# Rebalanced software pipeline across batches: product schedule, degree and z placement, layer-norm tail, and a kept copy of x

A Trainium2 kernel in raw Bass, reviewed for correctness before it was run.

## The reference

~~~python
import numpy as np
import jax
import jax.numpy as jnp
def _softmax(x, axis=-1):
    return jax.nn.softmax(x, axis=axis)
def _gelu(x):
    return jax.nn.gelu(x, approximate=True)
def _silu(x):
    return jax.nn.silu(x)
def _sigmoid(x):
    return jax.nn.sigmoid(x)
def _layernorm(x, axis=-1, eps=1e-05):
    m = jnp.mean(x, axis=axis, keepdims=True)
    v = jnp.var(x, axis=axis, keepdims=True)
    return (x - m) / jnp.sqrt(v + eps)
def _scatter_add(tgt, idx, src, axis=0):
    return tgt.at[idx].add(src)
def _segment_sum(src, seg, n):
    return jax.ops.segment_sum(src, seg, n)
kernel_name = 'mk_adj_resnorm_d1_adj_r2_8ff179'
def setup_inputs(seed: int=0):
    np.random.seed(seed)
    _w = jnp.asarray
    def _rec_inputs():
        import jax
        import jax.numpy as jnp
        _gk = jax.random.key(seed)
        x = -0.000929 + 1 * jax.random.normal(jax.random.fold_in(_gk, 1), (8, 2048, 64), jnp.float32)
        _w = (1.0 + jnp.arange(2048, dtype=jnp.float32)) ** (-0.5)
        _w = _w / _w.mean()
        _pij = jnp.clip(0.00390625 * _w[:, None] * _w[None, :], 0.0, 1.0)
        _a = jax.random.uniform(jax.random.fold_in(_gk, 2), (8, 2048, 2048)) < _pij
        _a = jnp.logical_or(_a, jnp.eye(2048, dtype=bool))
        _af = _a.astype(jnp.float32)
        _af = _af * jax.random.uniform(jax.random.fold_in(_gk, 3), (8, 2048, 2048), jnp.float32, 0.05, 1)
        adj = _af
        return (x, adj)
    x, adj = _rec_inputs()
    def _L0_gnn_setup():
        import jax, jax.numpy as jnp
        import numpy as np
        B, N, C, R = (4, 2048, 64, 16)
        EPS = 1e-12
        key = jax.random.key(seed)
        k_x, k_w, k_u = jax.random.split(key, 3)
        x = jax.random.normal(k_x, (B, N, C), dtype=jnp.float32)
        W = jax.random.uniform(k_w, (B, N, N), dtype=jnp.float32)
        U = 0.01 * jax.random.normal(k_u, (N, R), dtype=jnp.float32)
        w_scale = jnp.asarray(1.0, dtype=jnp.float32)
        return {'x': x, 'W': W, 'U': U, 'w_scale': w_scale}
    _L0_gnn_all = _L0_gnn_setup()
    _L0_gnn_in = {k: v for k, v in _L0_gnn_all.items() if k in ('U', 'w_scale')}
    del _L0_gnn_all
    return {'x': x, 'adj': adj, 'L0_gnn_U': _L0_gnn_in['U'], 'L0_gnn_w_scale': _L0_gnn_in['w_scale']}
def reference(x, adj, L0_gnn_U, L0_gnn_w_scale):
    import jax
    import jax.numpy as jnp
    def _L0_gnn_ref(x, W, U, w_scale):
        import jax, jax.numpy as jnp
        import numpy as np
        B, N, C, R = (4, 2048, 64, 16)
        EPS = 1e-12
        Ws = 0.5 * (W + jnp.swapaxes(W, -1, -2))
        A = jax.nn.sigmoid(U @ U.T)
        K = Ws * A[None, :, :]
        deg = jnp.maximum(K.sum(axis=-1), EPS)
        d = jax.lax.rsqrt(deg)
        K = K * d[:, :, None] * d[:, None, :]
        return w_scale * jnp.einsum('bnm,bmc->bnc', K, x)
    x = _layernorm(x + _L0_gnn_ref(x, adj, L0_gnn_U, L0_gnn_w_scale), axis=-1)
    return x
_drawn_inputs = setup_inputs
def setup_inputs(seed=0):
    import zlib
    import numpy as np
    out = dict(_drawn_inputs(seed))
    spreads = {}
    factors = {'L0_gnn_U': 64.0}
    for name, (base, spread) in spreads.items():
        noise = np.random.default_rng([zlib.crc32(name.encode()), seed]).standard_normal(out[name].shape)
        drawn = base * np.exp(spread * noise) if base else spread * noise
        out[name] = jnp.asarray(drawn.astype(out[name].dtype))
    for name, factor in factors.items():
        out[name] = (out[name] * factor).astype(out[name].dtype)
    return out
~~~

## The kernel before

This version passed the check below.

~~~python
from contextlib import ExitStack
import numpy as np
import concourse.bass as bass
from concourse import mybir
ALU = mybir.AluOpType
ACT = mybir.ActivationFunctionType
F32 = mybir.dt.float32
F32R = mybir.dt.float32r
AX_X = mybir.AxisListType.X
P = 128
G = 4
UW = G * P
DEG_EPS = 1e-12
LN_EPS = 1e-5
STEPS = [(1, 0), (1, 1), (0, 0), (2, 0), (3, 1), (3, 0), (2, 1), (3, 2), (2, 2), (3, 3)]
HALF0_STEP = 6
LOADS = [u for i, j in STEPS for u in (((i, j), (j, i)) if i != j else ((i, j),))]
PAIRS = [((1, 0), (0, 1)), ((0, 0), (1, 1)), ((0, 2), (0, 3)), ((1, 2), (1, 3)),
         ((2, 0), (3, 1)), ((3, 0), (2, 1)), ((3, 2), (2, 3)), ((2, 2), (3, 3))]
PAIR_OF = {u: q for q, pair in enumerate(PAIRS) for u in pair}
def lower_width(step, r):
    i, j = STEPS[step]
    return UW if i != j else P * (r + 1)
def upper_rows(step):
    return G if STEPS[step][0] != STEPS[step][1] else G - 1
LOWER = [(s, r) for s in range(len(STEPS)) for r in range(G)]
UPPER = [(s, r) for s in range(len(STEPS)) for r in range(upper_rows(s))]
NL, NU, NQ = len(LOWER), len(UPPER), len(PAIRS)
UPPERS_TO = [sum(upper_rows(t) for t in range(s + 1)) for s in range(len(STEPS))]
A_AT = [sum(lower_width(*g) for g in LOWER[:n]) for n in range(NL + 1)]
CARRIED = range(4, NQ)
CARRIED_PARTS = [4, 4, 3, 3, 2]
OWN_PARTS = {8: 4, 9: 4, 10: 8}
YT_STEP = 5
Y_COPY_STEP = 4
def kernel_body(nc, x, adj, u, w_scale, out):
    B, N, C = x.shape
    R = u.shape[1]
    NC = N // P
    NU_SIDE = N // UW
    assert N == NU_SIDE * UW and 2 * C == P and 4 * R <= P and NU_SIDE == 4
    with ExitStack() as ctx:
        def sb(name, shape, dt=F32, scope=ctx):
            return scope.enter_context(nc.sbuf_tensor(name, shape, dt))
        def sem(name):
            return ctx.enter_context(nc.semaphore(name))
        with ExitStack() as early:
            ut_a = sb("ut_a", [P, N], F32R, early)
            ut_b = sb("ut_b", [P, N], F32R, early)
            stack_a = sb("stack_a", [P, NC, P], F32, early)
            stack_b = sb("stack_b", [P, NC, P], F32, early)
        place = [(2, 2), (3, 3), (3, 2), (2, 3)]
        place += [n for n in LOADS if n not in place]
        K = {n: sb(f"k_{n[0]}{n[1]}", [P, G, UW]) for n in place}
        A = sb("gate", [P, A_AT[NL]])
        xt = sb("xt", [P, NC, C])
        z = sb("z", [P, NC, C])
        h = sb("h", [P, NC, C])
        y_sb = sb("y_sb", [P, 2, UW])
        ident = sb("ident", [P, P])
        deg_parts = sb("deg_parts", [P, NC, 5])
        deg = sb("deg", [P, NC])
        d = sb("d", [P, NC])
        f = sb("f", [P, NC])
        minus_half = sb("minus_half", [P, NC])
        mean = sb("mean", [P, NC])
        var = sb("var", [P, NC])
        rstd = sb("rstd", [P, NC])
        ws = sb("ws", [P, 1])
        u_sb = h[:, :, :].rearrange("p n c -> p (n c)")[:, 0:NC * R].rearrange("p (n r) -> p n r", n=NC)
        tw = ctx.enter_context(nc.psum_tensor("tw", [P, 2, UW], F32))
        kt = ctx.enter_context(nc.psum_tensor("kt", [P, 2, UW], F32))
        yp = ctx.enter_context(nc.psum_tensor("yp", [P, 2, UW], F32))
        yt = ctx.enter_context(nc.psum_tensor("yt", [P, 2, UW], F32))
        loaded = {n: sem(f"loaded_{n[0]}{n[1]}") for n in LOADS}
        u_loaded, ws_loaded, x_loaded, out_stored = sem("u_loaded"), sem("ws_loaded"), sem("x_loaded"), sem("out_stored")
        const_ready, ident_ready = sem("const_ready"), sem("ident_ready")
        high_ready, stack_ready = sem("high_ready"), sem("stack_ready")
        ut_done, ut_copied = sem("ut_done"), sem("ut_copied")
        uu_done, gate_ready = sem("uu_done"), sem("gate_ready")
        tw_done, sum_done, lower_done = sem("tw_done"), sem("sum_done"), sem("lower_done")
        kt_done, upper_done = sem("kt_done"), sem("upper_done")
        deg_summed, deg_ready, d_ready, z_ready = sem("deg_summed"), sem("deg_ready"), sem("d_ready"), sem("z_ready")
        prod_done, y_copied, yt_done = sem("prod_done"), sem("y_copied"), sem("yt_done")
        f_ready, y_scaled, h_ready = sem("f_ready"), sem("y_scaled"), sem("h_ready")
        h_summed, mean_ready, centered, squared = sem("h_summed"), sem("mean_ready"), sem("centered"), sem("squared")
        sq_summed, var_ready, rstd_ready, normed = sem("sq_summed"), sem("var_ready"), sem("rstd_ready"), sem("normed")
        first_unit = {m: min(q for q, pair in enumerate(PAIRS) for n in pair if n[1] == m) for m in range(NU_SIDE)}
        last_unit = {m: max(q for q, pair in enumerate(PAIRS) for n in pair if n[1] == m) for m in range(NU_SIDE)}
        def rows_of(t, b):
            return t[b, :, :].rearrange("(n p) c -> p n c", p=P)
        def per_row(v, n0, n1):
            return v[:, n0:n1].unsqueeze(2).broadcast_to([P, n1 - n0, C])
        block = ctx.enter_context(nc.Block())
        @block.sync
        def _(sp):
            def load_unit(b, n):
                i, j = n
                src = adj[b, i * UW:(i + 1) * UW, j * UW:(j + 1) * UW].rearrange("(g p) m -> p g m", p=P)
                sp.dma_start(K[n][:, :, :], src).then_inc(loaded[n], 16)
            sp.dma_start(u_sb, u.rearrange("(n p) r -> p n r", p=P)).then_inc(u_loaded, 16)
            for n in LOADS:
                if n in ((3, 2), (2, 3)):
                    sp.wait_ge(ut_done, 8)
                if n in ((2, 2), (3, 3)):
                    sp.wait_ge(uu_done, NL)
                load_unit(0, n)
            with sp.Fori(1, B) as b:
                passed = -1
                for n in LOADS:
                    if PAIR_OF[n] > passed:
                        passed = PAIR_OF[n]
                        sp.wait_ge(prod_done, b * NQ + (passed + 1 - NQ))
                    load_unit(b, n)
                sp.wait_ge(normed, b)
                sp.dma_start(rows_of(out, b - 1), h[:, :, :]).then_inc(out_stored, 16)
            sp.wait_ge(normed, B)
            sp.dma_start(rows_of(out, B - 1), h[:, :, :]).then_inc(out_stored, 16)
            sp.wait_ge(out_stored, 16 * B)
        @block.gpsimd
        def _(pool):
            nc.gpsimd.memset(ident[:, :], 0.0).then_inc(const_ready, 1)
            pool.wait_ge(const_ready, 1)
            nc.gpsimd.affine_select(out=ident[:, :], in_=ident[:, :], compare_op=ALU.not_equal, fill=1.0,
                                    base=0, pattern=[[-1, P]], channel_multiplier=1).then_inc(ident_ready, 1)
            nc.gpsimd.memset(minus_half[:, :], -0.5).then_inc(const_ready, 1)
            pool.wait_ge(const_ready, 2)
            def norm(b):
                pool.wait_ge(y_scaled, 2 * b + 2)
                nc.gpsimd.tensor_tensor(h[:, :, :], h[:, :, :], xt[:, :, :], ALU.add).then_inc(h_ready, 1)
                pool.wait_ge(mean_ready, b + 1)
                nc.gpsimd.tensor_tensor(h[:, :, :], h[:, :, :], per_row(mean, 0, NC),
                                        ALU.add).then_inc(centered, 1)
                pool.wait_ge(var_ready, b + 1)
                nc.gpsimd.tensor_tensor(rstd[:, :], var[:, :], minus_half[:, :], ALU.pow).then_inc(rstd_ready, 1)
                pool.wait_ge(rstd_ready, b + 1)
                nc.gpsimd.tensor_tensor(h[:, :, :], h[:, :, :], per_row(rstd, 0, NC),
                                        ALU.mult).then_inc(normed, 1)
            def degrees(b, half):
                pool.wait_ge(deg_ready, 2 * b + half + 1)
                s = slice(8 * half, 8 * half + 8)
                nc.gpsimd.tensor_tensor(d[:, s], deg[:, s], minus_half[:, s], ALU.pow).then_inc(d_ready, 1)
            degrees(0, 0)
            degrees(0, 1)
            with pool.Fori(1, B) as b:
                norm(b - 1)
                degrees(b, 0)
                degrees(b, 1)
            norm(B - 1)
        @block.tensor
        def _(pe):
            def transpose_adjacency(b, s, r, first):
                i, j = STEPS[s]
                g = s * G + r
                if r == 0:
                    pe.wait_ge(loaded[(j, i)], b * 16 + 16)
                if not (first and g < 2):
                    pe.wait_ge(sum_done, b * NL + (g - 1))
                for c in range(lower_width(s, r) // P):
                    t = pe.transpose(tw[:, g % 2, c * P:(c + 1) * P], K[(j, i)][:, c, r * P:(r + 1) * P],
                                     ident[:, :])
                t.then_inc(tw_done, 1)
            def transpose_rows(b, s, r, first):
                i, j = STEPS[s]
                g = UPPER.index((s, r))
                if r == 0:
                    pe.wait_ge(lower_done, b * NL + G * (s + 1))
                if not (first and g < 2):
                    pe.wait_ge(upper_done, b * NU + (g - 1))
                chunks = range(G) if i != j else range(r + 1, G)
                for k, c in enumerate(chunks):
                    t = pe.transpose(kt[:, g % 2, k * P:(k + 1) * P], K[(i, j)][:, c, r * P:(r + 1) * P],
                                     ident[:, :])
                t.then_inc(kt_done, 1)
            def product(b, q, c, first=False):
                if c == 0:
                    half = max(n[0] for n in PAIRS[q]) // 2
                    if q in (0, 4):
                        pe.wait_ge(z_ready, 2 * b + half + 1)
                    if q == 0 and not first:
                        pe.wait_ge(y_copied, 2 * b)
                for n, m in PAIRS[q]:
                    at = (m % 2) * C
                    t = pe.matmul(yp[at:at + C, m // 2, :], z[:, n * G + c, :], K[(n, m)][:, c, :],
                                  start=(q == first_unit[m] and c == 0), stop=(q == last_unit[m] and c == G - 1))
                if c == G - 1:
                    t.then_inc(prod_done, 1)
            def transpose_y(b, first):
                for k in range(2):
                    pe.wait_ge(y_copied, 2 * b + (k + 1))
                    if k == 0 and not first:
                        pe.wait_ge(y_scaled, 2 * b)
                    for c in range(G):
                        t = pe.transpose(yt[:, k, c * P:(c + 1) * P], y_sb[:, k, c * P:(c + 1) * P], ident[:, :])
                    t.then_inc(yt_done, 1)
            def outer_product(g):
                s, r = LOWER[g]
                i, j = STEPS[s]
                if g >= 2:
                    pe.wait_ge(gate_ready, g - 1)
                w = lower_width(s, r)
                pe.matmul(yt[:, g % 2, 0:w], ut_a[:, (i * G + r) * P:(i * G + r + 1) * P],
                          ut_b[:, j * UW:j * UW + w], start=True, stop=True).then_inc(uu_done, 1)
            def steps(b, first):
                carried = [(q, c) for q in CARRIED for c in range(G)]
                own = [(q, c) for q in range(NQ) if q not in CARRIED for c in range(G)]
                for s in range(len(STEPS) + 1):
                    parts = []
                    if s < len(CARRIED_PARTS) and not first:
                        parts = [(b - 1, *p) for p in carried[:CARRIED_PARTS[s]]]
                        carried = carried[CARRIED_PARTS[s]:]
                    elif s in OWN_PARTS:
                        parts = [(b, *p) for p in own[:OWN_PARTS[s]]]
                        own = own[OWN_PARTS[s]:]
                    if first and s < 8:
                        for g in range(5 * s, 5 * s + 5):
                            outer_product(g)
                    if s == YT_STEP and not first:
                        transpose_y(b - 1, False)
                    ups = upper_rows(s - 1) if s else 0
                    for r in range(G + 1):
                        if r < G and s < len(STEPS):
                            transpose_adjacency(b, s, r, first)
                        for part in parts[r * len(parts) // G:(r + 1) * len(parts) // G]:
                            product(*part, first=first)
                        if s and 1 <= r <= ups:
                            transpose_rows(b, s - 1, r - 1, first)
            pe.wait_ge(ident_ready, 1)
            for k, (src, dst) in enumerate([(stack_a, yp), (stack_a, yt), (stack_b, tw), (stack_b, kt)]):
                if k % 2 == 0:
                    pe.wait_ge(stack_ready, k // 2 + 1)
                for n in range(8):
                    t = pe.transpose(dst[:, n // G, (n % G) * P:(n % G + 1) * P], src[:, 8 * (k % 2) + n, :],
                                     ident[:, :])
                    if n % G == G - 1:
                        t.then_inc(ut_done, 1)
            pe.wait_ge(ut_copied, 8)
            steps(0, True)
            with pe.Fori(1, B) as b:
                steps(b, False)
            for q in CARRIED:
                for c in range(G):
                    product(B - 1, q, c)
            transpose_y(B - 1, False)
        @block.scalar
        def _(act):
            def gate_row(g):
                w = lower_width(*LOWER[g])
                act.wait_ge(uu_done, g + 1)
                nc.scalar.activation(A[:, A_AT[g]:A_AT[g] + w], yt[:, g % 2, 0:w],
                                     ACT.Sigmoid).then_inc(gate_ready, 1)
            def upper_row(b, s, r):
                i, j = STEPS[s]
                g = UPPER.index((s, r))
                c0, part = (0, i) if i != j else (P * (r + 1), 4)
                n = j * G + r
                act.wait_ge(kt_done, b * NU + (g + 1))
                nc.scalar.activation(K[(j, i)][:, r, c0:UW], kt[:, g % 2, 0:UW - c0], ACT.Copy,
                                     accum_out=deg_parts[:, n, part:part + 1]).then_inc(upper_done, 1)
            def copy_y(b):
                act.wait_ge(prod_done, b * NQ + NQ)
                for k in range(2):
                    nc.scalar.activation(y_sb[:, k, :], yp[:, k, :], ACT.Copy).then_inc(y_copied, 1)
            def square(b):
                act.wait_ge(centered, b + 1)
                nc.scalar.activation(y_sb[:, :, :].rearrange("p k w -> p (k w)"),
                                     h[:, :, :].rearrange("p n c -> p (n c)"), ACT.Square).then_inc(squared, 1)
            def load_x(b):
                act.dma_start(xt[:, :, :], rows_of(x, b)).then_inc(x_loaded, 16)
            def steps(b, first):
                for s in range(len(STEPS) + 1):
                    if first and s < 8:
                        for g in range(5 * s, 5 * s + 5):
                            gate_row(g)
                    for r in range(upper_rows(s - 1) if s else 0):
                        upper_row(b, s - 1, r)
                    if first:
                        continue
                    if s == Y_COPY_STEP:
                        act.wait_ge(sq_summed, b - 1) if False else None
                        copy_y(b - 1)
                    if s == 6:
                        act.wait_ge(h_ready, b)
                        load_x(b)
                    if s == 7:
                        square(b - 1)
            act.dma_start(ws[:, :], w_scale.partition_broadcast(P)).then_inc(ws_loaded, 16)
            load_x(0)
            act.wait_ge(ut_done, 8)
            for k in range(4):
                src = (tw, kt)[k // 2]
                nc.scalar.activation(ut_b[:, k * UW:(k + 1) * UW], src[:, k % 2, :], ACT.Copy).then_inc(ut_copied, 1)
            steps(0, True)
            with act.Fori(1, B) as b:
                steps(b, False)
            copy_y(B - 1)
            square(B - 1)
        @block.vector
        def _(dve):
            def add_row(b, g):
                s, r = LOWER[g]
                w = lower_width(s, r)
                row = K[STEPS[s]][:, r, 0:w]
                if r == 0:
                    dve.wait_ge(loaded[STEPS[s]], b * 16 + 16)
                dve.wait_ge(tw_done, b * NL + (g + 1))
                nc.vector.tensor_tensor(row, tw[:, g % 2, 0:w], row, ALU.add).then_inc(sum_done, 1)
            def gate_product(b, g, first):
                s, r = LOWER[g]
                i, j = STEPS[s]
                w = lower_width(s, r)
                row = K[(i, j)][:, r, 0:w]
                if first:
                    dve.wait_ge(gate_ready, g + 1)
                dve.wait_ge(sum_done, b * NL + (g + 1))
                nc.vector.tensor_tensor_reduce(row, row, A[:, A_AT[g]:A_AT[g] + w], 1.0, 0.0, ALU.mult, ALU.add,
                                               deg_parts[:, i * G + r, j:j + 1]).then_inc(lower_done, 1)
            def make_z(b, half, first):
                n0, n1 = 8 * half, 8 * half + 8
                top = len(STEPS) - 1 if half else HALF0_STEP
                dve.wait_ge(lower_done, b * NL + G * (top + 1))
                dve.wait_ge(upper_done, b * NU + UPPERS_TO[top])
                nc.vector.tensor_reduce(deg[:, n0:n1], deg_parts[:, n0:n1, :], AX_X, ALU.add).then_inc(deg_summed, 1)
                dve.wait_ge(deg_summed, 2 * b + (half + 1))
                nc.vector.tensor_scalar(deg[:, n0:n1], deg[:, n0:n1], 0.5, DEG_EPS, ALU.mult,
                                        ALU.max).then_inc(deg_ready, 1)
                dve.wait_ge(d_ready, 2 * b + (half + 1))
                dve.wait_ge(x_loaded, b * 16 + 16)
                if not first:
                    dve.wait_ge(prod_done, b * NQ)
                nc.vector.tensor_tensor(z[:, n0:n1, :], xt[:, n0:n1, :], per_row(d, n0, n1),
                                        ALU.mult).then_inc(z_ready, 1)
            def scale_y(b, first):
                nc.vector.tensor_scalar(f[:, :], d[:, :], ws[:, 0:1], 0.5, ALU.mult, ALU.mult).then_inc(f_ready, 1)
                dve.wait_ge(f_ready, b + 1)
                if not first:
                    dve.wait_ge(out_stored, b * 16)
                for k in range(2):
                    dve.wait_ge(yt_done, 2 * b + (k + 1))
                    src = yt[:, k, :].rearrange("p (c half e) -> p half c e", c=G, half=2)
                    fk = f[:, 8 * k:8 * k + 8].rearrange("p (half c) -> p half c", half=2).unsqueeze(3)
                    dst = h[:, 8 * k:8 * k + 8, :].rearrange("p (half c) e -> p half c e", half=2)
                    nc.vector.tensor_tensor(dst, src, fk.broadcast_to([P, 2, G, C]),
                                            ALU.mult).then_inc(y_scaled, 1)
            def row_mean(b):
                dve.wait_ge(h_ready, b + 1)
                nc.vector.tensor_reduce(mean[:, :], h[:, :, :], AX_X, ALU.add).then_inc(h_summed, 1)
                dve.wait_ge(h_summed, b + 1)
                nc.vector.tensor_scalar(mean[:, :], mean[:, :], -1.0 / C, None, ALU.mult).then_inc(mean_ready, 1)
            def row_var(b):
                dve.wait_ge(squared, b + 1)
                nc.vector.tensor_reduce(var[:, :], y_sb[:, :, :].rearrange("p k (n c) -> p (k n) c", c=C), AX_X,
                                        ALU.add).then_inc(sq_summed, 1)
                dve.wait_ge(sq_summed, b + 1)
                nc.vector.tensor_scalar(var[:, :], var[:, :], 1.0 / C, LN_EPS, ALU.mult,
                                        ALU.add).then_inc(var_ready, 1)
            def steps(b, first):
                for g in range(NL + 1):
                    if g < NL:
                        add_row(b, g)
                    if g:
                        gate_product(b, g - 1, first)
                    if g == G * 6 and not first:
                        scale_y(b - 1, False)
                    if g == G * 7 and not first:
                        row_mean(b - 1)
                    if g == G * 8 - 2 and not first:
                        row_var(b - 1)
                    if g == G * 8:
                        make_z(b, 0, first)
                make_z(b, 1, first)
            nc.vector.memset(deg_parts[:, :, :], 0.0)
            nc.vector.memset(stack_a[:, :, 4 * R:P], 0.0)
            nc.vector.memset(stack_b[:, :, 4 * R:P], 0.0)
            dve.wait_ge(u_loaded, 16)
            for part, t in ((0, stack_a), (2, stack_a), (0, stack_b), (1, stack_b)):
                last = nc.vector.tensor_copy(t[:, :, part * R:(part + 1) * R].bitcast(F32R), u_sb)
            last.then_inc(high_ready, 1)
            dve.wait_ge(high_ready, 1)
            high = stack_a[:, :, 0:R]
            for t, parts in ((stack_a, (1, 3)), (stack_b, (2, 3))):
                for part in parts:
                    last = nc.vector.tensor_tensor(t[:, :, part * R:(part + 1) * R], u_sb, high, ALU.subtract)
                last.then_inc(stack_ready, 1)
            for k in range(4):
                dve.wait_ge(ut_done, k + 1)
                nc.vector.tensor_copy(ut_a[:, k * UW:(k + 1) * UW], (yp, yt)[k // 2][:, k % 2, :]).then_inc(ut_copied, 1)
            dve.wait_ge(ws_loaded, 16)
            steps(0, True)
            with dve.Fori(1, B) as b:
                steps(b, False)
            scale_y(B - 1, False)
            row_mean(B - 1)
            row_var(B - 1)
_INS = ["x", "adj", "L0_gnn_U", "L0_gnn_w_scale"]
def kernel(**inputs):
    import concourse.bacc as bacc
    from concourse.bass_utils import run_bass_kernel_spmd
    nc = bacc.Bacc("TRN2", target_bir_lowering=False, num_devices=1, dynamic_dma_scratch_size=4096)
    arrays, args = {}, []
    for name in _INS:
        a = np.ascontiguousarray(inputs[name])
        if a.ndim == 0:
            a = a.reshape(1)
        arrays[f"in_{name}_dram"] = a
        args.append(nc.dram_tensor(f"in_{name}_dram", a.shape, mybir.dt.from_np(a.dtype), kind="ExternalInput").ap())
    shape = inputs["x"].shape
    args.append(nc.dram_tensor("out_dram", shape, mybir.dt.from_np(np.dtype("float32")), kind="ExternalOutput").ap())
    kernel_body(nc, *args)
    result = run_bass_kernel_spmd(nc, [arrays], core_ids=[0])
    return result.results[0]["out_dram"]
~~~

## The change

The change moves more of each batch's products into the next batch's iteration: pairs 0 and 1 stay with their own batch, and pairs 2 to 7 are spread over steps 0 to 6 of the next one. It splits the degree sum from the making of z, so that VectorE keeps working while GpSimd computes the power. It also staggers the scale, mean and variance stages of the previous batch. A ScalarE copy `x_keep` lets the next x load start at step 2 instead of after the residual add.

~~~diff
--- before.py
+++ after.py
@@ -27,13 +27,13 @@
 UPPER = [(s, r) for s in range(len(STEPS)) for r in range(upper_rows(s))]
 NL, NU, NQ = len(LOWER), len(UPPER), len(PAIRS)
 UPPERS_TO = [sum(upper_rows(t) for t in range(s + 1)) for s in range(len(STEPS))]
 A_AT = [sum(lower_width(*g) for g in LOWER[:n]) for n in range(NL + 1)]
-CARRIED = range(4, NQ)
-CARRIED_PARTS = [4, 4, 3, 3, 2]
-OWN_PARTS = {8: 4, 9: 4, 10: 8}
-YT_STEP = 5
-Y_COPY_STEP = 4
+OWN = 2
+CARRIED_PARTS = [6, 2, 3, 4, 3, 3, 3]
+OWN_PARTS = [0] * 8 + [2, 2, 4]
+LAST_CARRIED_STEP = len(CARRIED_PARTS) - 1
+SCALE_Y_AT, MEAN_AT, VAR_AT, DEG0_AT, Z0_AT = 30, 34, 38, 32, 35
 def kernel_body(nc, x, adj, u, w_scale, out):
     B, N, C = x.shape
     R = u.shape[1]
     NC = N // P
@@ -53,8 +53,9 @@
         place += [n for n in LOADS if n not in place]
         K = {n: sb(f"k_{n[0]}{n[1]}", [P, G, UW]) for n in place}
         A = sb("gate", [P, A_AT[NL]])
         xt = sb("xt", [P, NC, C])
+        x_keep = sb("x_keep", [P, NC, C])
         z = sb("z", [P, NC, C])
         h = sb("h", [P, NC, C])
         y_sb = sb("y_sb", [P, 2, UW])
         ident = sb("ident", [P, P])
@@ -73,8 +74,9 @@
         yp = ctx.enter_context(nc.psum_tensor("yp", [P, 2, UW], F32))
         yt = ctx.enter_context(nc.psum_tensor("yt", [P, 2, UW], F32))
         loaded = {n: sem(f"loaded_{n[0]}{n[1]}") for n in LOADS}
         u_loaded, ws_loaded, x_loaded, out_stored = sem("u_loaded"), sem("ws_loaded"), sem("x_loaded"), sem("out_stored")
+        x_kept = sem("x_kept")
         const_ready, ident_ready = sem("const_ready"), sem("ident_ready")
         high_ready, stack_ready = sem("high_ready"), sem("stack_ready")
         ut_done, ut_copied = sem("ut_done"), sem("ut_copied")
         uu_done, gate_ready = sem("uu_done"), sem("gate_ready")
@@ -124,14 +126,17 @@
             nc.gpsimd.affine_select(out=ident[:, :], in_=ident[:, :], compare_op=ALU.not_equal, fill=1.0,
                                     base=0, pattern=[[-1, P]], channel_multiplier=1).then_inc(ident_ready, 1)
             nc.gpsimd.memset(minus_half[:, :], -0.5).then_inc(const_ready, 1)
             pool.wait_ge(const_ready, 2)
-            def norm(b):
+            def add_x(b):
                 pool.wait_ge(y_scaled, 2 * b + 2)
-                nc.gpsimd.tensor_tensor(h[:, :, :], h[:, :, :], xt[:, :, :], ALU.add).then_inc(h_ready, 1)
+                pool.wait_ge(x_kept, b + 1)
+                nc.gpsimd.tensor_tensor(h[:, :, :], h[:, :, :], x_keep[:, :, :], ALU.add).then_inc(h_ready, 1)
+            def center(b):
                 pool.wait_ge(mean_ready, b + 1)
                 nc.gpsimd.tensor_tensor(h[:, :, :], h[:, :, :], per_row(mean, 0, NC),
                                         ALU.add).then_inc(centered, 1)
+            def divide(b):
                 pool.wait_ge(var_ready, b + 1)
                 nc.gpsimd.tensor_tensor(rstd[:, :], var[:, :], minus_half[:, :], ALU.pow).then_inc(rstd_ready, 1)
                 pool.wait_ge(rstd_ready, b + 1)
                 nc.gpsimd.tensor_tensor(h[:, :, :], h[:, :, :], per_row(rstd, 0, NC),
@@ -142,12 +147,16 @@
                 nc.gpsimd.tensor_tensor(d[:, s], deg[:, s], minus_half[:, s], ALU.pow).then_inc(d_ready, 1)
             degrees(0, 0)
             degrees(0, 1)
             with pool.Fori(1, B) as b:
-                norm(b - 1)
+                add_x(b - 1)
                 degrees(b, 0)
+                center(b - 1)
+                divide(b - 1)
                 degrees(b, 1)
-            norm(B - 1)
+            add_x(B - 1)
+            center(B - 1)
+            divide(B - 1)
         @block.tensor
         def _(pe):
             def transpose_adjacency(b, s, r, first):
                 i, j = STEPS[s]
@@ -173,11 +182,10 @@
                                      ident[:, :])
                 t.then_inc(kt_done, 1)
             def product(b, q, c, first=False):
                 if c == 0:
-                    half = max(n[0] for n in PAIRS[q]) // 2
                     if q in (0, 4):
-                        pe.wait_ge(z_ready, 2 * b + half + 1)
+                        pe.wait_ge(z_ready, 2 * b + q // 4 + 1)
                     if q == 0 and not first:
                         pe.wait_ge(y_copied, 2 * b)
                 for n, m in PAIRS[q]:
                     at = (m % 2) * C
@@ -201,31 +209,30 @@
                 w = lower_width(s, r)
                 pe.matmul(yt[:, g % 2, 0:w], ut_a[:, (i * G + r) * P:(i * G + r + 1) * P],
                           ut_b[:, j * UW:j * UW + w], start=True, stop=True).then_inc(uu_done, 1)
             def steps(b, first):
-                carried = [(q, c) for q in CARRIED for c in range(G)]
-                own = [(q, c) for q in range(NQ) if q not in CARRIED for c in range(G)]
+                carried = [(b - 1, q, c) for q in range(OWN, NQ) for c in range(G)]
+                own = [(b, q, c) for q in range(OWN) for c in range(G)]
                 for s in range(len(STEPS) + 1):
                     parts = []
-                    if s < len(CARRIED_PARTS) and not first:
-                        parts = [(b - 1, *p) for p in carried[:CARRIED_PARTS[s]]]
-                        carried = carried[CARRIED_PARTS[s]:]
-                    elif s in OWN_PARTS:
-                        parts = [(b, *p) for p in own[:OWN_PARTS[s]]]
-                        own = own[OWN_PARTS[s]:]
+                    if s <= LAST_CARRIED_STEP and not first:
+                        at = sum(CARRIED_PARTS[:s])
+                        parts += carried[at:at + CARRIED_PARTS[s]]
+                    at = sum(OWN_PARTS[:s])
+                    parts += own[at:at + OWN_PARTS[s]]
                     if first and s < 8:
                         for g in range(5 * s, 5 * s + 5):
                             outer_product(g)
-                    if s == YT_STEP and not first:
-                        transpose_y(b - 1, False)
                     ups = upper_rows(s - 1) if s else 0
                     for r in range(G + 1):
                         if r < G and s < len(STEPS):
                             transpose_adjacency(b, s, r, first)
                         for part in parts[r * len(parts) // G:(r + 1) * len(parts) // G]:
                             product(*part, first=first)
                         if s and 1 <= r <= ups:
                             transpose_rows(b, s - 1, r - 1, first)
+                        if s == LAST_CARRIED_STEP + 1 and r == 1 and not first:
+                            transpose_y(b - 1, False)
             pe.wait_ge(ident_ready, 1)
             for k, (src, dst) in enumerate([(stack_a, yp), (stack_a, yt), (stack_b, tw), (stack_b, kt)]):
                 if k % 2 == 0:
                     pe.wait_ge(stack_ready, k // 2 + 1)
@@ -237,9 +244,9 @@
             pe.wait_ge(ut_copied, 8)
             steps(0, True)
             with pe.Fori(1, B) as b:
                 steps(b, False)
-            for q in CARRIED:
+            for q in range(OWN, NQ):
                 for c in range(G):
                     product(B - 1, q, c)
             transpose_y(B - 1, False)
         @block.scalar
@@ -264,8 +271,14 @@
             def square(b):
                 act.wait_ge(centered, b + 1)
                 nc.scalar.activation(y_sb[:, :, :].rearrange("p k w -> p (k w)"),
                                      h[:, :, :].rearrange("p n c -> p (n c)"), ACT.Square).then_inc(squared, 1)
+            def keep_x(b, first):
+                act.wait_ge(x_loaded, b * 16 + 16)
+                if not first:
+                    act.wait_ge(h_ready, b)
+                nc.scalar.activation(x_keep[:, :, :].rearrange("p n c -> p (n c)"),
+                                     xt[:, :, :].rearrange("p n c -> p (n c)"), ACT.Copy).then_inc(x_kept, 1)
             def load_x(b):
                 act.dma_start(xt[:, :, :], rows_of(x, b)).then_inc(x_loaded, 16)
             def steps(b, first):
                 for s in range(len(STEPS) + 1):
@@ -275,22 +288,25 @@
                     for r in range(upper_rows(s - 1) if s else 0):
                         upper_row(b, s - 1, r)
                     if first:
                         continue
-                    if s == Y_COPY_STEP:
-                        act.wait_ge(sq_summed, b - 1) if False else None
+                    if s == 2:
+                        act.wait_ge(z_ready, 2 * b)
+                        act.wait_ge(x_kept, b)
+                        load_x(b)
+                    if s == LAST_CARRIED_STEP:
                         copy_y(b - 1)
-                    if s == 6:
-                        act.wait_ge(h_ready, b)
-                        load_x(b)
-                    if s == 7:
+                    if s == SCALE_Y_AT // G + 1:
+                        keep_x(b, False)
+                    if s == MEAN_AT // G + 1:
                         square(b - 1)
             act.dma_start(ws[:, :], w_scale.partition_broadcast(P)).then_inc(ws_loaded, 16)
             load_x(0)
             act.wait_ge(ut_done, 8)
             for k in range(4):
                 src = (tw, kt)[k // 2]
                 nc.scalar.activation(ut_b[:, k * UW:(k + 1) * UW], src[:, k % 2, :], ACT.Copy).then_inc(ut_copied, 1)
+            keep_x(0, True)
             steps(0, True)
             with act.Fori(1, B) as b:
                 steps(b, False)
             copy_y(B - 1)
@@ -314,17 +330,19 @@
                     dve.wait_ge(gate_ready, g + 1)
                 dve.wait_ge(sum_done, b * NL + (g + 1))
                 nc.vector.tensor_tensor_reduce(row, row, A[:, A_AT[g]:A_AT[g] + w], 1.0, 0.0, ALU.mult, ALU.add,
                                                deg_parts[:, i * G + r, j:j + 1]).then_inc(lower_done, 1)
-            def make_z(b, half, first):
+            def sum_degrees(b, half):
                 n0, n1 = 8 * half, 8 * half + 8
                 top = len(STEPS) - 1 if half else HALF0_STEP
                 dve.wait_ge(lower_done, b * NL + G * (top + 1))
                 dve.wait_ge(upper_done, b * NU + UPPERS_TO[top])
                 nc.vector.tensor_reduce(deg[:, n0:n1], deg_parts[:, n0:n1, :], AX_X, ALU.add).then_inc(deg_summed, 1)
                 dve.wait_ge(deg_summed, 2 * b + (half + 1))
                 nc.vector.tensor_scalar(deg[:, n0:n1], deg[:, n0:n1], 0.5, DEG_EPS, ALU.mult,
                                         ALU.max).then_inc(deg_ready, 1)
+            def make_z(b, half, first):
+                n0, n1 = 8 * half, 8 * half + 8
                 dve.wait_ge(d_ready, 2 * b + (half + 1))
                 dve.wait_ge(x_loaded, b * 16 + 16)
                 if not first:
                     dve.wait_ge(prod_done, b * NQ)
@@ -359,16 +377,19 @@
                     if g < NL:
                         add_row(b, g)
                     if g:
                         gate_product(b, g - 1, first)
-                    if g == G * 6 and not first:
+                    if g == SCALE_Y_AT and not first:
                         scale_y(b - 1, False)
-                    if g == G * 7 and not first:
+                    if g == DEG0_AT:
+                        sum_degrees(b, 0)
+                    if g == MEAN_AT and not first:
                         row_mean(b - 1)
-                    if g == G * 8 - 2 and not first:
+                    if g == Z0_AT:
+                        make_z(b, 0, first)
+                    if g == VAR_AT and not first:
                         row_var(b - 1)
-                    if g == G * 8:
-                        make_z(b, 0, first)
+                sum_degrees(b, 1)
                 make_z(b, 1, first)
             nc.vector.memset(deg_parts[:, :, :], 0.0)
             nc.vector.memset(stack_a[:, :, 4 * R:P], 0.0)
             nc.vector.memset(stack_b[:, :, 4 * R:P], 0.0)
~~~

## The check

The check is the build for the chip, then a run in the instruction-level simulator with its race detector on. The run must end, and the outputs must be finite and agree with the reference within bounds. The ways it can end:

A. it passes
B. a data race: two accesses to the same memory (SBUF, PSUM or DRAM) that nothing orders, a PSUM bank conflict among them
C. a semaphore race: a wait that different increments can meet, or an increment or clear that is not ordered with a wait and can change what the wait sees
D. deadlock or hang: instructions wait on each other for ever, whether the build finds the cycle, the simulator stops, or the run times out
E. NaN or inf turns up in an output or on the way
F. wrong values: finite, but they differ from the reference by more than the check allows
G. a read of memory that was never written or still holds another tile's data, or an access out of bounds
H. the build refuses the kernel: no space, an operand or instruction that the hardware rules do not allow, or a check of the builder such as low-precision accumulation
I. the chip stops the program with an error

## The review, before the run

**Least trusted place: the first own product against `Z0_AT`.**

PE and VectorE are in-order streams tied only by semaphores (the Trainium skill, "Trainium Architecture — The Big Picture"). Program order inside each stream therefore matters.

- `LOWER` numbers rows as g = 4s + r, so step 8 holds g = 32 to 35.
- `OWN_PARTS[8]` is 2. The slice `parts[r * len(parts) // G:(r + 1) * len(parts) // G]` gives [0:0] for r=0, [0:1] for r=1, [1:1] for r=2 and [1:2] for r=3.
- `product(b, 0, 0)` therefore sits after `transpose_adjacency(b, 8, 1)` (g=33) and before the transposes of g=34 and g=35.
- That product waits on `pe.wait_ge(z_ready, 2 * b + q // 4 + 1)`, which is 1 in the first pass.
- The first `z_ready` increment comes from `make_z(b, 0, first)` at `g == Z0_AT`, which is 35. VectorE must first pass `add_row(34)` and `add_row(35)`, which wait for `tw_done` of 35 and 36.
- With PE parked, `tw_done` is 34. VectorE finishes g=33 and stops in `add_row(0, 34)`.

PE waits for VectorE and VectorE waits for PE. `own` is scheduled with `first` true as well, so this happens in `steps(0, True)`, before any loop trip. The old code made z at g=32, which needs `tw_done` 33. The first product followed the transpose of g=32, so that order closed.

**Second cycle: carried products against loads.** This one would appear at b=1 if the first were cured.

- Cumulative `CARRIED_PARTS` is 6, 8, 11, 15, 18, 21, 24. Pair 4 occupies indices 8 to 11, so its last chunk (index 11) falls in step 3, r=0, after `transpose_adjacency(b, 3, 0)`.
- That transpose waits for `loaded[(0, 2)]` to reach 32.
- The sync engine issues (2,0) and then (0,2) only after `sp.wait_ge(prod_done, b * NQ + (passed + 1 - NQ))` with passed=4, which is 5.
- At that point `prod_done` is 2 (own) + 2 (pairs 2 and 3) = 4. The fifth increment lies behind the blocked transpose.
- The old table finished pair 4 in step 0.

**Checked and found safe**

- Part counts: carried parts total 24 = 6·4 and own parts total 8 = 2·4. Pair order is kept, so `start`/`stop` and `prod_done` would stay consistent.
- `z_ready` index: `q // 4` equals the old `half`, because pairs 0 to 3 use rows of units 0 and 1 only.
- `xt` reuse: `load_x(b)` waits for `z_ready` 2b and `x_kept` b, which cover both remaining readers. GpSimd now reads `x_keep`.
- `x_keep` reuse: `keep_x(b)` waits for `x_loaded` and for `h_ready` b, so the earlier add has finished reading.
- Overwriting `z`: `make_z` still waits for `prod_done` b·NQ in later trips.
- Overwriting `d` half 0: VectorE issues `sum_degrees(b, 0)` at g=32, and `scale_y(b-1)` at g=30 waits for `f_ready`, so `f` has been read out of `d` first.
- GpSimd order `add_x`, `degrees(b,0)`, `center`, `divide`, `degrees(b,1)` matches VectorE's order of scale, degree sum, mean, z and variance.
- `sum_degrees(0,0)` at g=32 needs `lower_done` 28 and step 6's upper rows, which PE transposes in step 7. It can complete, so nothing blocks earlier in the first pass.
- `keep_x(0, True)` waits only for the x DMA that ScalarE has already issued.
- SBUF: K takes 131072 bytes per partition, the gate 69632, and four 4096-byte buffers (`xt`, `z`, `h`, `y_sb`) 16384. About 1.3 KB is small tensors and `x_keep` adds 4096, for roughly 222.5 KB in total. The 224 KiB partition less the 4096-byte scratch is 225280 bytes, so it fits.
- Numerics: the formulas and dtypes are unchanged.

The first pass stops with PE on `z_ready`, VectorE on `tw_done`, and the other engines waiting behind them. No changed access before that point is unordered.

Chances: A 2%, B 2%, C 1%, D 92%, E 0.5%, F 1%, G 0.5%, H 1%, I 0%.

Forecast: D

## The result

The version deadlocked.

~~~text
DeadlockException: Deadlock detected!
simulate(): machine quiescent with 28 timeline(s) still parked — deadlock:
  core 0 I-1535: parked on DeviceAcquire { device: Engine { engine: Activation, component: WAIT_STAGE }, role: OTHER, parts: DeviceParts { mask: 65535, mode: 0 } }
  core 0 I-1535: parked on SemWait { wait: SyncWait { sync_type: semaphore, id: 132, ant_name: Some("kt_done"), wait_mode: sem_ge_imm, wait_value: Some(27), wait_reg: None }, receive_overhead_ns: 8 }
  core 0 I-1537: parked on DeviceAcquire { device: Engine { engine: Activation, component: WAIT_STAGE }, role: OTHER, parts: DeviceParts { mask: 65535, mode: 0 } }
  core 0 I-1539: parked on DeviceAcquire { device: Engine { engine: Activation, component: WAIT_STAGE }, role: OTHER, parts: DeviceParts { mask: 65535, mode: 0 } }
  core 0 I-1541: parked on DeviceAcquire { device: Engine { engine: Activation, component: WAIT_STAGE }, role: OTHER, parts: DeviceParts { mask: 65535, mode: 0 } }
  core 0 I-1543: parked on DeviceAcquire { device: Engine { engine: Activation, component: WAIT_STAGE }, role: OTHER, parts: DeviceParts { mask: 65535, mode: 0 } }
  core 0 I-1545: parked on DeviceAcquire { device: Engine { engine: Activation, component: WAIT_STAGE }, role: OTHER, parts: DeviceParts { mask: 65535, mode: 0 } }
  core 0 I-1547: parked on DeviceAcquire { device: Engine { engine: Activation, component: ISSUE_QUEUE }, role: OTHER, parts: DeviceParts { mask: 65535, mode: 0 } }
  core 0 I-1547: parked on DeviceAcquire { device: Engine { engine: Activation, component: SEQ }, role: OTHER, parts: DeviceParts { mask: 65535, mode: 0 } }
  core 0 I-1945: parked on SemWait { wait: SyncWait { sync_type: semaphore, id: 129, ant_name: Some("tw_done"), wait_mode: sem_ge_imm, wait_value: Some(35), wait_reg: None }, receive_overhead_ns: 7 }
  core 0 I-1947: parked on DeviceAcquire { device: Engine { engine: DVE, component: WAIT_STAGE }, role: OTHER, parts: DeviceParts { mask: 65535, mode: 0 } }
  core 0 I-201: parked on SemWait { wait: SyncWait { sync_type: semaphore, id: 135, ant_name: Some("deg_ready"), wait_mode: sem_ge_imm, wait_value: Some(2), wait_reg: None }, receive_overhead_ns: 35 }
  core 0 I-203: parked on DeviceAcquire { device: Engine { engine: Pool, component: WAIT_STAGE }, role: OTHER, parts: DeviceParts { mask: 65535, mode: 0 } }
  core 0 I-2341: parked on SemWait { wait: SyncWait { sync_type: semaphore, id: 138, ant_name: Some("prod_done"), wait_mode: sem_ge_reg, wait_value: None, wait_reg: Some("SP_tmp_80") }, receive_overhead_ns: 0 }
[cut]
~~~

## The repair

A later version passed the same check. Against the failing version:

~~~diff
--- before.py
+++ after.py
@@ -29,9 +29,10 @@
 UPPERS_TO = [sum(upper_rows(t) for t in range(s + 1)) for s in range(len(STEPS))]
 A_AT = [sum(lower_width(*g) for g in LOWER[:n]) for n in range(NL + 1)]
 OWN = 2
-CARRIED_PARTS = [6, 2, 3, 4, 3, 3, 3]
-OWN_PARTS = [0] * 8 + [2, 2, 4]
+CARRIED_PARTS = [8, 4, 2, 3, 3, 2, 2]
+OWN_PARTS = [0] * 9 + [4, 4]
 LAST_CARRIED_STEP = len(CARRIED_PARTS) - 1
+KEEP_STEP, SQUARE_STEP, XLOAD_STEP = 8, 9, 2
 SCALE_Y_AT, MEAN_AT, VAR_AT, DEG0_AT, Z0_AT = 30, 34, 38, 32, 35
 def kernel_body(nc, x, adj, u, w_scale, out):
     B, N, C = x.shape
@@ -289,15 +290,15 @@
                         upper_row(b, s - 1, r)
                     if first:
                         continue
-                    if s == 2:
+                    if s == XLOAD_STEP:
                         act.wait_ge(z_ready, 2 * b)
                         act.wait_ge(x_kept, b)
                         load_x(b)
                     if s == LAST_CARRIED_STEP:
                         copy_y(b - 1)
-                    if s == SCALE_Y_AT // G + 1:
+                    if s == KEEP_STEP:
                         keep_x(b, False)
-                    if s == MEAN_AT // G + 1:
+                    if s == SQUARE_STEP:
                         square(b - 1)
             act.dma_start(ws[:, :], w_scale.partition_broadcast(P)).then_inc(ws_loaded, 16)
             load_x(0)
~~~

## Which parts matter

Each of these was run through the same check:

- only the part of the repair at lines 32 to 35 (from `CARRIED_PARTS = [6, 2, 3, 4, 3, 3, 3]`) of the failing version: passed the check

## Why

**The fault.** The own-product table and the place where z is made were moved against each other: `OWN_PARTS = [0] * 8 + [2, 2, 4]` and `Z0_AT` = 35 cannot both hold.

**PE order, first pass, step 8.** Step 8 covers rows g = 32 to 35. Two parts are assigned, and `parts[r * len(parts) // G:(r + 1) * len(parts) // G]` gives nothing at r = 0 and one part at r = 1. PE therefore issues, in this order:

- the adjacency transpose of g = 33;
- `product(0, 0, 0)`, which waits in `pe.wait_ge(z_ready, 2 * b + q // 4 + 1)` for 1;
- `transpose_rows(0, 7, 0)`;
- the transposes of g = 34 and 35.

**VectorE order.** It issues `add_row(0, 34)`, then `add_row(0, 35)`, and `make_z(0, 0, True)` only after that. This is the only source of the first `z_ready`.

**The cycle.** The two adds wait for `tw_done` 35 and 36. PE stands before the transposes that would raise it, with `tw_done` at 34. PE waits for VectorE's z, and VectorE waits for PE's transpose of g = 34.

**The tool text agrees.**

- A VectorE instruction is parked on `tw_done` at 35.
- ScalarE is parked on `kt_done` at 27. Steps 0 to 6 have 26 upper rows, so the 27th is `transpose_rows(0, 7, 0)`, which sits behind the parked product.
- GpSimd is parked on `deg_ready` at 2, so `sum_degrees(0, 0)` at g = 32 did run.
- SP is parked on `prod_done`. Its first wait in trip b = 1 computes to 1, and no pair has finished.

PE's own entry is not in the printed part of the message. Its wait is read from the code.

**A second cycle, hidden by the first (not run by itself).** In `CARRIED_PARTS = [6, 2, 3, 4, 3, 3, 3]` the running sums are 6, 8, 11, 15. The last chunk of pair 4 has index 11, so it falls in step 3, after `transpose_adjacency(b, 3, 0)`.

At b = 1 that transpose waits for `loaded[(0, 2)]` to reach 32. SP issues that load only after `prod_done` reaches 5. Pairs 0 to 3 give 4, and the fifth increment comes from the product behind the waiting transpose.

**The repair.** The hunk with the tables passed alone, so it holds the cure.

- `OWN_PARTS = [0] * 9 + [4, 4]` puts the first own product after the transpose of g = 36, so `tw_done` can reach 37 before PE waits. That transpose needs `sum_done` 35, which `add_row(34)` gives, and `make_z` needs only `tw_done` 36.
- `CARRIED_PARTS = [8, 4, 2, 3, 3, 2, 2]` ends pair 4 in step 1, before step 3 asks for its loads. Later pairs also finish in time: pair 5 in step 3 (loads needed in step 5), pair 6 in step 4 (needed in step 7) and pair 7 in step 6 (needed in step 8).

By the code, each edit removes a real cycle; nothing is silenced. `KEEP_STEP`, `SQUARE_STEP` and `XLOAD_STEP` are new names for the same numbers: 30 // 4 + 1 = 8, 34 // 4 + 1 = 9, and 2. They have nothing to do with the fault.

**Not settled by a run.** The two tables were not tried separately. By the code, the new `OWN_PARTS` alone would stop at b = 1, and the new `CARRIED_PARTS` alone would still stop in the first pass.

## On a chip

It would hang on a chip too, because both waits can be met only by an instruction later in the other engine's stream, and the engines would stop until the run times out. This rests on the code and on the Trainium skill's "Debugging Trainium Hangs", which names an unsatisfiable set of semaphore waits as a cause of kernel hangs; nothing was run on a chip.

## The review in hindsight

The forecast and the cause were right. The deciding step was expanding the slice for two parts: "The slice ... gives [0:0] for r=0, [0:1] for r=1". That put the first product after g = 33 and before g = 34. The review then set this against `Z0_AT` at 35 and counted `tw_done` to 34.

Its prediction that VectorE "stops in `add_row(0, 34)`" matches the parked wait for `tw_done` 35. Comparing with the old order, where z was made at g = 32 and the product followed the same row, showed what had changed.

The second cycle, through pair 4 and the load of (0,2), agrees with the repair, which changes that table as well. No run shows that cycle by itself. There is no real flaw in the argument; it could have added that ScalarE would stop at `kt_done` 27.

## What to carry to other kernels

When work is moved within hand-ordered engine streams, write down for each wait the last increment it needs and the instructions ahead of that increment on the producing engine. None of those may depend on something behind the wait. Expand slicing formulas with the new counts, since going from four parts to two can move an item by a whole row. Do the same for loads gated on buffer release: where one engine does both, the product that frees a buffer must come before the first wait for that buffer's next load, and so must the products that release the loads queued ahead of it (here the wait for (0,2) hung on pair 4, which frees (2,0)). Go on looking after the first cycle is found, because a hang in the first pass hides any in later trips.
